# Two-layer selective-scan and mixture-of-experts model over 64 curve-ordered images

A Trainium2 kernel in raw Bass, and a series of changes to it. Each change is traced through the code, then its result is given.

The kernel takes 64 images in 32 units of two, 512 tokens each, and splits each unit's state scan into 48 blocks (16 state groups by 3 channel chunks). In a block the tensor engine replicates rows through `rep` and adds finished `drive` slots into the `y` banks, the scalar engine copies `rep` and makes decays by Exp, the Vector engine scans, and GpSimd multiplies `drive` by `bc_rep`. `PLAN` places steps of the previous unit (`POST`) and of the next one (`PRE`) between the blocks. Semaphore counts per unit, held by `Signal`, order the engines. The prologues prepare the constants once, counted by `loaded`, `setup_dve` (16) and `setup_act` (2).

## The inputs

The reference program's inputs, by name, type and shape:

~~~text
x: float32 [64, 3, 112, 112]
L0_tok_curve: int32 [256, 2]
L0_tok_proj_w: float32 [192, 3]
L0_tok_proj_b: float32 [192]
L0_attn_Win: float32 [768, 192]
L0_attn_conv_w: float32 [384, 1, 7]
L0_attn_conv_b: float32 [384]
L0_attn_Wx: float32 [448, 384]
L0_attn_A_log: float32 [384, 32]
L0_attn_D: float32 [384]
L0_attn_Wout: float32 [192, 384]
L0_attn_ln_g: float32 [192]
L0_attn_ln_b: float32 [192]
L0_ffn_weight: float32 [192, 192]
L1_attn_ln_g: float32 [192]
L1_attn_ln_b: float32 [192]
L1_attn_W_in: float32 [192, 384]
L1_attn_b_in: float32 [384]
L1_attn_W_conv: float32 [384, 1, 4]
L1_attn_b_conv: float32 [384]
L1_attn_W_xp: float32 [384, 208]
L1_attn_b_xp: float32 [208]
L1_attn_W_dt: float32 [384, 16]
L1_attn_b_dt: float32 [16]
L1_attn_W_us: float32 [16, 192]
L1_attn_b_us: float32 [192]
L1_attn_W_out: float32 [384, 192]
L1_attn_b_out: float32 [192]
L1_ffn_gate_weight: float32 [8, 192]
L1_ffn_gate_bias: float32 [8]
L1_ffn_w1: float32 [8, 128, 192]
L1_ffn_w2: float32 [8, 192, 128]
L1_ffn_w3: float32 [8, 128, 192]
L1_ffn_sw1: float32 [128, 192]
L1_ffn_sw2: float32 [192, 128]
L1_ffn_sw3: float32 [128, 192]
~~~

## The kernel

This version passes the check below. Parts that the changes do not touch are left out, as marked.

~~~python
import concourse.bass as bass
from concourse import mybir
from contextlib import ExitStack
import numpy as np
F32, BF16, I32 = mybir.dt.float32, mybir.dt.bfloat16, mybir.dt.int32
ALU, ACT, AX = mybir.AluOpType, mybir.ActivationFunctionType, mybir.AxisListType
IMAGES, CH, SIDE = 64, 3, 112
L, DM, DI, DS = 256, 192, 384, 32
TAPS0, TAPS1, N16 = 7, 4, 16
E, INTER = 8, 128
PAIR = 2
TOK = PAIR * L
UNITS = IMAGES // PAIR
TILES = TOK // 128
KC, KM = 96, DM // 96
CI = DI // 128
NG = 2
GROUPS = DS // NG
BLOCKS = GROUPS * CI
NA, NX = 2, 3
LAG = 2
ROUTE_OPS, SETUP_DVE, SETUP_ACT = 29, 16, 2
LOG_MAX = 88.0
PAD = TAPS0 - 1
EPS = 1e-5
BIG = 3.0e38
def columns(widths):
    at, start = {}, 0
    for name, w in widths:
        at[name] = (start, w)
        start += w
    return at, start
W128, N128 = columns([
    ("ident", 128), ("wx_bc", CI * 192), ("wx_d", CI * DI), ("wout", CI * DM), ("wo_x", 2 * DM),
    ("wxp", CI * DM), ("wsd", CI * 48), ("w2", (E + 1) * DM), ("a_log", CI * DS), ("cw0", CI * TAPS0),
    ("cb0", CI), ("dskip", CI), ("b_in", CI), ("cw1", CI * TAPS1), ("cb1", CI), ("part", 1), ("m1", 1),
    ("m2", 1), ("pw", CH * DM), ("pb", DM), ("gbias", E), ("ones", 128), ("b_out", DM), ("b_dt", 1),
    ("b_ds", 1), ("k", L), ("w_us", DM), ("lt4", 16), ("lt8", 64), ("half", TILES), ("eps", TILES)])
W96, N96 = columns([
    ("win", KM * 2 * DI), ("ffn", KM * DM), ("w_in", KM * DI), ("wo_y", KM * DM), ("gate", KM * E),
    ("w1", KM * (E + 1) * INTER), ("w3", KM * (E + 1) * INTER), ("g0", KM), ("b0", KM), ("g1", KM),
    ("b1", KM), ("by1", KM), ("by2", KM)])
POST = ["outproj", "res1", "norm1", "x1T", "ffn", "res2", "norm2", "prenorm", "xnT", "w_in", "conv1",
        "gate1", "xd", "dt", "decay", "states", "y1", "w_out", "res3", "norm3", "x3T", "gate", "route", "cwT"] + \
       [f"expert{e}" for e in range(E + 1)] + ["experts_end", "norm4"]
PRE = ["gather", "embed", "norm0", "x0T", "xz0", "xz1", "xz2", "xc_end", "bc", "bc_low", "delta0", "delta1", "delta2"]
def side_plan():
    plan = {b: [] for b in range(BLOCKS)}
    first, last = 3, BLOCKS - 4
    steps = [("post", s) for s in POST] + [("pre", s) for s in PRE]
    for n, s in enumerate(steps):
        plan[first + n * (last - first) // (len(steps) - 1)].append(s)
    return plan
PLAN = side_plan()
TAIL_BLOCK = 2
class Unit:
    def __init__(self, n, parity):
        self.n, self.parity = n, parity
        self.has_previous = not isinstance(n, int) or n > 0
    def nth(self, per_unit, k):
        return self.n * per_unit + k
    def before(self, per_unit, k):
        return self.n * per_unit + (k - per_unit)
def build(nc, x, curve, p128, p96, sel, sel_e, out, units=UNITS):
    ctx = ExitStack()
    with ctx:
        def sb(name, shape, dt=F32):
            return ctx.enter_context(nc.sbuf_tensor(name, shape, dt))
        def sem(name):
            return ctx.enter_context(nc.semaphore(name))
# ... lines 71 to 74 left out
        def p(name, rows=128, **dims):
            a, w = W128[name]
            v = w128[0:rows, a:a + w]
            return v.rearrange("p (a b) -> p a b", **dims) if dims else v
        def q(name, **dims):
            a, w = W96[name]
            v = w96[:, a:a + w]
            return v.rearrange("p (a b) -> p a b", **dims) if dims else v
        ident = p("ident")
        wx_bc, wx_d, wout = p("wx_bc", a=CI), p("wx_d", a=CI), p("wout", a=CI)
        wo_x, wxp, wsd, w2 = p("wo_x", a=2), p("wxp", a=CI), p("wsd", a=CI), p("w2", a=E + 1)
        a_neg, cw0, cb0, dskip = p("a_log", a=CI), p("cw0", a=CI), p("cb0"), p("dskip")
        b_in, cw1, cb1, part = p("b_in"), p("cw1", a=CI), p("cb1"), p("part", SIDE)
        m1, m2, pw, pb = p("m1", 96), p("m2", 96), p("pw", SIDE, a=CH), p("pb")
        gbias, ones, b_out, b_dt, b_ds = p("gbias"), p("ones", 1), p("b_out", 1), p("b_dt", N16), p("b_ds")
        ktab, w_us, lt4, lt8, half, eps = p("k", N16), p("w_us", N16), p("lt4", a=4), p("lt8", a=8), p("half"), p("eps")
        win, ffn_w, w_in, wo_y = q("win", a=KM), q("ffn", a=KM), q("w_in", a=KM), q("wo_y", a=KM)
        gate_w, w1, w3 = q("gate", a=KM), q("w1", a=KM), q("w3", a=KM)
        g0, b0, g1, b1, by1, by2 = (q(n) for n in ("g0", "b0", "g1", "b1", "by1", "by2"))
        decay = sb("decay", [128, NA, NG, TOK])
        drive = sb("drive", [128, NX, NG, TOK])
        bc_rep = sb("bc_rep", [128, 2, 2, NG, TOK])
# ... lines 97 to 102 left out
        xn = sb("xn", [128, TILES, DM])
        xT = sb("xT", [KC, KM, TOK])
        convin = sb("convin", [128, CI, PAIR, PAD + L])
        act1 = sb("act1", [128, CI, TOK])
        th = sb("th", [128, 3, TOK])
        stats, mv, rstd = sb("stats", [128, TILES, 6]), sb("mv", [128, TILES, 2]), sb("rstd", [128, TILES])
        spare = sb("spare", [128, 1])
        S = sb("S", [128, 7, TOK])
        gt_ = sb("gt_", [128, 308])
        cwT = sb("cwT", [3 * E, TOK], BF16)
        hb = sb("hb", [128, TILES * E], BF16)
        curve_i = S[0:SIDE, 0, :].bitcast(I32).rearrange("p (a n) -> p a n", a=2)
        masked = S[0:SIDE, 0:3, :]
# ... lines 116 to 125 left out
        y = [ctx.enter_context(nc.psum_tensor(f"y{c}", [128, TOK], F32)) for c in range(CI)]
        rep = ctx.enter_context(nc.psum_tensor("rep", [128, TOK], F32))
        T = [ctx.enter_context(nc.psum_tensor(f"T{c}", [128, TOK], F32)) for c in range(4)]
        def two(bank):
            return T[bank][:, 0:2 * DM].rearrange("p (a d) -> p a d", a=2)
        class Signal:
            def __init__(self, name, per_unit, step=1):
                self.sem, self.per_unit, self.step = sem(name), per_unit * step, step
            def of(self, unit, k=None):
                return self.sem, unit.nth(self.per_unit, self.per_unit if k is None else k * self.step)
            def before(self, unit):
                return self.sem, unit.nth(self.per_unit, 0)
        loaded, setup_act, setup_dve = sem("loaded"), sem("setup_act"), sem("setup_dve")
# ... lines 139 to 179 left out
        def run_units(eng, prologue, body, epilogue):
            prologue(Unit(0, 0))
            def one(n, parity):
                body(Unit(n, parity), Unit(n - 1, 1 - parity) if not isinstance(n, int) or n > 0 else None,
                     Unit(n + 1, 1 - parity) if not isinstance(n, int) or n < units - 1 else None)
            one(0, 0)
            one(1, 1)
            if units > 4:
                with eng.Fori(1, units // 2 - 1) as j:
                    one(j * 2, 0)
                    one(j * 2 + 1, 1)
            if units > 2:
                one(units - 2, 0)
                one(units - 1, 1)
            epilogue(Unit(units - 1, 1))
# ... lines 195 to 203 left out
        def rep_jobs(b):
            return [(i // NG, i % NG) for i in ((0, 1), (2,), (3,))[b % CI]]
        def rep_target(U, W, b):
            g = b // CI + 1
            return (U, g) if g < GROUPS else (W, 0)
# ... lines 209 to 225 left out
            def body(U, V, W):
                if W:
                    load_images(W)
                if V:
                    store(V)
# ... lines 231 to 233 left out
        def _(pe):
# ... lines 235 to 254 left out
                def step(V):
                    pe.wait_ge(*post_norm.of(V, TILES * norm))
                    transposes(src, (2, 3), post_tp)
# ... lines 258 to 302 left out
            def down(V, e):
# ... lines 304 to 310 left out
                last.then_inc(expert_down.sem, 1)
            def expert(e):
                def step(V, U, b):
                    if e == 0:
                        pe.wait_ge(*cwT_act.of(V))
                    else:
                        pe.wait_ge(*expert_hid.of(V, 2 * e - 1))
                    for i, w in ((0, w1), (1, w3)):
                        if i and e:
                            pe.wait_ge(*expert_hid.of(V, 2 * e))
                        for c in range(KM):
                            last = mm(T[i][:, :], w[:, c, e * INTER:(e + 1) * INTER], xT[:, c, :],
                                      start=(c == 0), stop=(c == KM - 1))
                        last.then_inc(expert_up.sem, 1)
                    if e < E:
                        if rep_reader[0]:
                            pe.wait_ge(*rep_reader[0])
                        elif U:
                            pe.wait_ge(*rep_out.of(*rep_done(U, b)))
                        mm(rep[:, :], sel_e_sb[:, e, :], cwT[:, :], start=True, stop=True).then_inc(crep_mm.sem, 1)
                        rep_reader[0] = crep_out.of(V, e + 1)
                    if e:
                        down(V, e - 1)
                return step
            def experts_end(V):
                down(V, E)
            def gather(W, V):
                pe.wait_ge(*img_in.of(W))
                if W.has_previous:
                    pe.wait_ge(*delta_dve.before(W))
                if V:
                    pe.wait_ge(*res_dve.of(V))
                for ch in range(CH):
                    for b in range(PAIR):
                        last = mm(T[ch][0:SIDE, b * L:(b + 1) * L], img[:, b * CH + ch, :], row_hot[:, :],
                                  start=True, stop=True)
                    last.then_inc(gather_pe.sem, 1)
            def embed(W):
                pe.wait_ge(*gather_dve.of(W))
                for k in range(TILES):
                    token_major(two((3, 0)[k // 2]), k, [(masked[:, ch, tok(k)], pw[:, ch, :]) for ch in range(CH)],
                                embed_pe)
            def x0T(W):
                pe.wait_ge(*pre_norm.of(W))
                transposes(xn, (2, 3), pre_tp)
            def xz(m):
                def step(W):
                    if m == 0:
                        pe.wait_ge(*pre_xT.of(W))
                    else:
                        pe.wait_ge(*xz_act.of(W, 3 * m - 1))
                        pe.wait_ge(*xz_dve.of(W, 9 * m - 1))
                    for i in range(2):
                        for c in range(KM):
                            last = mm(T[i][:, :], win[:, c, i * DI + m * 128:i * DI + (m + 1) * 128], xT[:, c, :],
                                      start=(c == 0), stop=(c == KM - 1))
                        last.then_inc(xz_pe.sem, 1)
                return step
            def bc(W):
                pe.wait_ge(*xz_dve.of(W))
                for i in range(2):
                    for c in range(CI):
                        last = mm(T[i][0:96, :], wx_bc[:, c, i * 96:(i + 1) * 96], xc[:, c, :],
                                  start=(c == 0), stop=(c == CI - 1))
                    last.then_inc(bc_pe.sem, 1)
            def delta_step(m):
                def step(W):
                    if m == 2:
                        pe.wait_ge(*bc_dve.of(W, 2))
                    bank = (2, 3, 0)[m]
                    for c in range(CI):
                        last = mm(T[bank][:, :], wx_d[:, c, m * 128:(m + 1) * 128], xc[:, c, :],
                                  start=(c == 0), stop=(c == CI - 1))
                    last.then_inc(delta_pe.sem, 1)
                return step
            post = {"outproj": outproj, "x1T": post_transpose(0, xs, 1), "ffn": ffn, "xnT": post_transpose(1, xn, 3),
# ... lines 387 to 389 left out
            pre = {"embed": embed, "x0T": x0T, "xz0": xz(0), "xz1": xz(1), "xz2": xz(2), "bc": bc,
                   "delta0": delta_step(0), "delta1": delta_step(1), "delta2": delta_step(2)}
            def replicate(unit, g, i, s):
                n = 4 * g + 2 * i + s
                if n == 0:
                    pe.wait_ge(*bc_dve.of(unit))
                if rep_reader[0]:
                    pe.wait_ge(*rep_reader[0])
                    rep_reader[0] = None
                elif n or unit.has_previous:
                    pe.wait_ge(*rep_out.of(unit, n))
                mm(rep[:, :], sel_sb[:, NG * g + s, :], bc_st[:, unit.parity, i, :], start=True,
                   stop=True).then_inc(rep_mm.sem, 1)
            def rep_done(U, b):
                return U, 4 * (b // CI + 1) + (2, 3, 4)[b % CI]
            def add_up(U, b):
                g, c = b // CI, b % CI
                if g == 0:
                    if U.has_previous:
                        pe.wait_ge(*gated.before(U))
                    mm(y[c][:, :], diag_d[:, c, :], xc[:, c, :], start=True, stop=False,
                       skip_group_check=True).then_inc(diag_in.sem, 1)
                pe.wait_ge(*weighted.of(U, b + 1))
                for s in range(NG):
                    last = mm(y[c][:, :], ident, drive[:, b % NX, s, :], start=False,
                              stop=(g == GROUPS - 1 and s == NG - 1), skip_group_check=True)
                last.then_inc(summed.sem, 1)
            def first_group(W):
                for i in range(2):
                    for s in range(NG):
                        replicate(W, 0, i, s)
            def prologue(W):
                pe.wait_ge(setup_dve, SETUP_DVE)
                pe.wait_ge(setup_act, SETUP_ACT)
                pe.wait_ge(loaded, 5 * 16)
                gather(W, None)
                for s in PRE:
                    if s in pre:
                        pre[s](W)
                first_group(W)
            def side(kind, s, U, V, W, b):
                if kind == "post" and V:
                    if s in experts:
                        experts[s](V, U, b)
                    elif s in post:
                        post[s](V)
                if kind == "pre" and W:
                    if s == "gather":
                        gather(W, V)
                    elif s in pre:
                        pre[s](W)
            def body(U, V, W):
                for b in range(BLOCKS):
                    unit, g = rep_target(U, W, b)
                    if unit:
                        for i, s in rep_jobs(b):
                            replicate(unit, g, i, s)
                    if b >= LAG:
                        add_up(U, b - LAG)
                    elif V:
                        add_up(V, BLOCKS + b - LAG)
                    for kind, s in PLAN[b]:
                        side(kind, s, U, V, W, b)
            def epilogue(V):
                for b in range(BLOCKS - LAG, BLOCKS):
                    add_up(V, b)
                rep_reader[0] = rep_out.of(V)
                for s in POST:
                    side("post", s, None, V, None, 0)
            run_units(pe, prologue, body, epilogue)
        @block.scalar
        def _(act):
            f = nc.scalar.activation
            def post_evacuate(n, scale=None, bias=None):
                def step(V):
                    for c in range(KM):
                        act.wait_ge(*post_tp.of(V, KM * n + c + 1))
                        if scale is None:
                            f(xT[:, c, :], T[2 + c][0:KC, :], ACT.Copy).then_inc(post_xT.sem, 1)
                        else:
                            f(xT[:, c, :], T[2 + c][0:KC, :], ACT.Identity, scale=scale[:, c:c + 1],
                              bias=bias[:, c:c + 1]).then_inc(post_xT.sem, 1)
                return step
            def w_in_step(V):
                for m in range(CI):
                    act.wait_ge(*w_in_pe.of(V, m + 1))
                    f(convin[:, m, :, PAD:], halves(T[m][:, :]), ACT.Identity,
                      bias=b_in[:, m:m + 1]).then_inc(w_in_act.sem, 1)
            def conv1(V):
                for m in range(CI):
                    act.wait_ge(*conv1_dve.of(V, CI * (TAPS1 - 1) + m + 1))
                    f(th[:, m, :], act1[:, m, :], ACT.Tanh).then_inc(conv1_act.sem, 1)
            def xd(V):
                act.wait_ge(*xd_pe.of(V))
                f(s_e, T[3][0:N16, :], ACT.Abs, bias=b_dt).then_inc(xd_act.sem, 1)
                f(s_x, T[3][0:N16, :], ACT.Identity, bias=b_dt).then_inc(xd_act.sem, 1)
                f(s_ds, T[3][32:48, :], ACT.Identity, bias=b_ds[32:48, :]).then_inc(xd_act.sem, 1)
                act.wait_ge(*xd_act.of(V, 1))
                f(s_e, s_e, ACT.Exp, scale=-1.0).then_inc(xd_act.sem, 1)
                act.wait_ge(*xd_act.of(V, 4))
                f(s_dt, s_e, ACT.Ln, bias=1.0).then_inc(xd_act.sem, 1)
            def decay_step(V):
# ... lines 492 to 498 left out
                f(s_k, s_k, ACT.Tanh, scale=0.5).then_inc(decay_act.sem, 1)
            def y1(V):
                for c in range(KM):
                    act.wait_ge(*y1_pe.of(V, c + 1))
                    f(y1T[:, c, :], T[c][0:KC, :], ACT.Identity, bias=by1[:, c:c + 1]).then_inc(y1_act.sem, 1)
            def gate(V):
                act.wait_ge(*gate_pe.of(V))
                f(r_score, T[0][:, 0:TILES * E], ACT.Tanh, scale=0.5).then_inc(gate_act.sem, 1)
            def cw_transpose(V):
                act.wait_ge(*cwT_pe.of(V))
                f(cwT[:, :], T[0][0:3 * E, :], ACT.Copy).then_inc(cwT_act.sem, 1)
            def expert(e):
                def step(V):
                    act.wait_ge(*expert_up.of(V, 2 * e + 1))
                    f(th[:, e % 3, :], T[0][:, :], ACT.Tanh).then_inc(expert_tanh.sem, 1)
                    if e < E:
                        act.wait_ge(*crep_mm.of(V, e + 1))
                        if e >= 2:
                            act.wait_ge(*expert_scaled.of(V, e - 1))
                        f(crep[:, e % 2, :], rep[:, :], ACT.Copy).then_inc(crep_out.sem, 1)
                return step
            def x0T(W):
                for c in range(KM):
                    act.wait_ge(*pre_tp.of(W, c + 1))
# ... lines 523 to 527 left out
            def xz(m):
                def step(W):
                    act.wait_ge(*xz_pe.of(W, 2 * m + 1))
                    f(convin[:, m, :, PAD:], halves(T[0][:, :]), ACT.Copy).then_inc(xz_act.sem, 1)
                    act.wait_ge(*xz_pe.of(W, 2 * m + 2))
                    f(th[:, 0, :], T[1][:, :], ACT.Tanh).then_inc(xz_act.sem, 1)
                    tanh_xc(W, m)
                return step
            def bc(W):
                for i in range(2):
                    act.wait_ge(*bc_pe.of(W, i + 1))
                    f(hi16[:, i, :], T[i][0:96, :], ACT.Copy).then_inc(bc_act.sem, 1)
            def bc_low(W):
                for i in range(2):
                    act.wait_ge(*bc_dve.of(W, i + 1))
                    f(hi16[:, i, :], low[:, i, :], ACT.Copy).then_inc(bc_act.sem, 1)
            def delta_step(m):
                def step(W):
                    bank, r = (2, 3, 0)[m], m % 2
                    act.wait_ge(*delta_pe.of(W, m + 1))
                    if m == 2:
                        act.wait_ge(*delta_dve.of(W, 2))
                    f(soft[:, r, 0, :], T[bank][:, :], ACT.Abs).then_inc(delta_act.sem, 1)
                    act.wait_ge(*delta_act.of(W, 3 * m + 1))
                    f(soft[:, r, 0, :], soft[:, r, 0, :], ACT.Exp, scale=-1.0).then_inc(delta_act.sem, 1)
                    act.wait_ge(*delta_act.of(W, 3 * m + 2))
                    f(soft[:, r, 1, :], soft[:, r, 0, :], ACT.Ln, bias=1.0).then_inc(delta_act.sem, 1)
# ... lines 555 to 558 left out
            pre = {"x0T": x0T, "xz0": xz(0), "xz1": xz(1), "xz2": xz(2), "bc": bc, "bc_low": bc_low,
                   "delta0": delta_step(0), "delta1": delta_step(1), "delta2": delta_step(2)}
            def copy_rep(unit, g, i, s):
                n = 4 * g + 2 * i + s
                act.wait_ge(*rep_mm.of(unit, n + 1))
                if g >= 2 or unit.has_previous:
                    act.wait_ge(*weighted.of(unit, CI * (g - 1)))
                f(bc_rep[:, g % 2, i, s, :], rep[:, :], ACT.Copy).then_inc(rep_out.sem, 1)
            def decays(U, b):
# ... lines 568 to 572 left out
                for s in range(NG):
                    n = NG * g + s
                    last = f(halves(decay[:, b % NA, s, :])[:, :, 1:], halves(delta[:, U.parity, c, :])[:, :, 1:],
                             ACT.Exp, scale=a_neg[:, c, n:n + 1])
                last.then_inc(decay_ready.sem, 1)
            def prologue(W):
                act.wait_ge(loaded, 5 * 16)
                al = w128[:, W128["a_log"][0]:W128["a_log"][0] + CI * DS]
                act.wait_ge(setup_dve, 3)
                f(al, al, ACT.Exp).then_inc(setup_act, 1)
                fw = w96[:, W96["ffn"][0]:W96["ffn"][0] + KM * DM]
                f(fw, fw, ACT.Sign).then_inc(setup_act, 1)
                act.wait_ge(setup_dve, SETUP_DVE)
                for s in PRE:
                    if s in pre:
                        pre[s](W)
                for i in range(2):
                    for s in range(NG):
                        copy_rep(W, 0, i, s)
            def body(U, V, W):
                for b in range(BLOCKS):
                    decays(U, b)
                    unit, g = rep_target(U, W, b)
                    if unit:
                        for i, s in rep_jobs(b):
                            copy_rep(unit, g, i, s)
                    for kind, s in PLAN[b]:
                        if kind == "post" and V and s in post:
                            post[s](V)
                        if kind == "pre" and W and s in pre:
                            pre[s](W)
            def epilogue(V):
                for s in POST:
                    if s in post:
                        post[s](V)
            run_units(act, prologue, body, epilogue)
        @block.vector
        def _(dve):
            v = nc.vector
            def norm_stats(unit, src, stat, before):
                for k in range(TILES):
                    v.bn_stats(stats[:, k, :], src[:, k, :]).then_inc(stat.sem, 1)
                dve.wait_ge(*stat.of(unit, before + TILES))
                v.memset(spare[:, :], 0.0)
                for k in range(TILES):
                    v.bn_aggr(mv[:, k, :], stats[:, k, :]).then_inc(stat.sem, 1)
            def norm_apply(unit, dst, src, rst, norm, n):
                dve.wait_ge(*rst.of(unit, 2 * n + 2))
                for k in range(TILES):
                    v.tensor_scalar(dst[:, k, :], src[:, k, :], mv[:, k, 0:1], rstd[:, k:k + 1], ALU.subtract,
                                    ALU.mult).then_inc(norm.sem, 1)
            def res1(V):
                if V.has_previous:
                    dve.wait_ge(*out_done.before(V))
                for b in range(2):
                    dve.wait_ge(*outproj_pe.of(V, b + 1))
# ... lines 629 to 631 left out
                norm_stats(V, xs, post_stats, 0)
            def residual(n, pe_signal, bank, stat):
                def step(V):
                    for b in range(2):
                        dve.wait_ge(*pe_signal.of(V, b + 1 if pe_signal is not expert_down else None))
                        v.tensor_tensor(xs[:, 2 * b:2 * b + 2, :], xs[:, 2 * b:2 * b + 2, :], two(bank + b),
                                        ALU.add).then_inc(res_dve.sem, 1)
                    dve.wait_ge(*res_dve.of(V, 2 * n))
                    norm_stats(V, xs, post_stats, 8 * stat)
                return step
            def norm(n, dst):
                def step(V):
                    norm_apply(V, dst, xs, post_rstd, post_norm, n)
                    if n == 1:
                        dve.wait_ge(*post_norm.of(V, 2 * TILES))
                        norm_stats(V, xs, post_stats, 16)
                return step
            def conv1(V):
                for t in range(TAPS1):
                    for m in range(CI):
# ... lines 652 to 657 left out
                        else:
                            dve.wait_ge(*conv1_dve.of(V, CI * (t - 1) + m + 1))
                            v.scalar_tensor_tensor(halves(act1[:, m, :]), src, w, halves(act1[:, m, :]), ALU.mult,
                                                   ALU.add).then_inc(conv1_dve.sem, 1)
            def gate1(V):
                for m in range(CI):
                    dve.wait_ge(*conv1_act.of(V, m + 1))
                    v.scalar_tensor_tensor(act1[:, m, :], th[:, m, :], 1.0, act1[:, m, :], ALU.add,
                                           ALU.mult).then_inc(conv1_dve.sem, 1)
            def dt_step(V):
                dve.wait_ge(*xd_act.of(V))
                v.memset(halves(s_az)[:, :, 0:1], 0.0).then_inc(dt_dve.sem, 1)
                v.scalar_tensor_tensor(s_dt, s_e, 0.69, s_dt, ALU.mult, ALU.max).then_inc(dt_dve.sem, 1)
                dve.wait_ge(*dt_dve.of(V, 2))
                v.scalar_tensor_tensor(s_dt, s_x, 0.0, s_dt, ALU.max, ALU.add).then_inc(dt_dve.sem, 1)
                dve.wait_ge(*dt_dve.of(V, 3))
                v.tensor_tensor(halves(s_k), halves(s_dt), twice(ktab), ALU.mult).then_inc(dt_dve.sem, 1)
            def states_step(V):
                n = [0]
# ... lines 677 to 691 left out
            def route(V):
# ... lines 693 to 699 left out
                G = E // 2
# ... lines 701 to 739 left out
                def step(V):
                    dve.wait_ge(*expert_tanh.of(V, e + 1))
                    if e >= 2:
                        dve.wait_ge(*expert_down.of(V, e - 1))
                    v.scalar_tensor_tensor(hid[:, e % 2, :], th[:, e % 3, :], 1.0, T[0][:, :], ALU.add,
                                           ALU.mult).then_inc(expert_hid.sem, 1)
                    dve.wait_ge(*expert_up.of(V, 2 * e + 2))
                    dve.wait_ge(*expert_hid.of(V, 2 * e + 1))
                    v.tensor_tensor(hid[:, e % 2, :], hid[:, e % 2, :], T[1][:, :],
                                    ALU.mult).then_inc(expert_hid.sem, 1)
# ... lines 750 to 755 left out
            def embed(W):
                for b in range(2):
                    dve.wait_ge(*embed_pe.of(W, b + 1))
                    v.tensor_tensor(h0[:, W.parity, 2 * b:2 * b + 2, :], two((3, 0)[b]),
                                    pb.unsqueeze(1).broadcast_to([128, 2, DM]), ALU.add).then_inc(embed_dve.sem, 1)
                dve.wait_ge(*embed_dve.of(W))
                norm_stats(W, h0[:, W.parity], pre_stats, 0)
            def norm0(W):
                norm_apply(W, xn, h0[:, W.parity], pre_rstd, pre_norm, 0)
            def xc_gate(W, m):
# ... lines 766 to 768 left out
            def xz(m):
                def step(W):
                    if m:
                        xc_gate(W, m - 1)
                    elif W.has_previous:
                        dve.wait_ge(*diag_in.before(W))
                        dve.wait_ge(*delta_pool.before(W))
                    n = 9 * m
                    dve.wait_ge(*xz_act.of(W, 3 * m + 1))
                    for t in range(TAPS0):
                        src, w = convin[:, m, :, t:t + L], cw0[:, m, t:t + 1]
                        if t == 0:
                            v.tensor_scalar(halves(xc[:, m, :]), src, w, cb0[:, m:m + 1], ALU.mult,
                                            ALU.add).then_inc(xz_dve.sem, 1)
                        else:
                            dve.wait_ge(*xz_dve.of(W, n + t))
                            v.scalar_tensor_tensor(halves(xc[:, m, :]), src, w, halves(xc[:, m, :]), ALU.mult,
                                                   ALU.add).then_inc(xz_dve.sem, 1)
                    dve.wait_ge(*xz_act.of(W, 3 * m + 2))
                    v.scalar_tensor_tensor(gz[:, W.parity, m, :], th[:, 0, :], 1.0, T[1][:, :], ALU.add,
                                           ALU.mult).then_inc(xz_dve.sem, 1)
                return step
            def xc_end(W):
                xc_gate(W, CI - 1)
            def bc(W):
                for i in range(2):
                    dve.wait_ge(*bc_act.of(W, i + 1))
                    v.scalar_tensor_tensor(low[:, i, :], hi16[:, i, :], m1, T[i][0:96, :], ALU.mult,
                                           ALU.add).then_inc(bc_dve.sem, 1)
            def bc_low(W):
                for i in range(2):
                    dve.wait_ge(*bc_act.of(W, i + 3))
                    v.scalar_tensor_tensor(bc_st[:, W.parity, i, :], hi16[:, i, :], m2, low[:, i, :], ALU.mult,
                                           ALU.add).then_inc(bc_dve.sem, 1)
            def delta_step(m):
                def step(W):
                    bank, r = (2, 3, 0)[m], m % 2
                    dve.wait_ge(*delta_act.of(W, 3 * m + 3))
                    v.scalar_tensor_tensor(soft[:, r, 1, :], soft[:, r, 0, :], 0.69, soft[:, r, 1, :], ALU.mult,
                                           ALU.max).then_inc(delta_dve.sem, 1)
                    dve.wait_ge(*delta_dve.of(W, 2 * m + 1))
                    v.scalar_tensor_tensor(delta[:, W.parity, m, :], T[bank][:, :], 0.0, soft[:, r, 1, :], ALU.max,
                                           ALU.add).then_inc(delta_dve.sem, 1)
# ... lines 812 to 838 left out
            def tail(V):
                for c in range(CI):
                    dve.wait_ge(*summed.of(V, BLOCKS - CI + c + 1))
                    v.tensor_tensor(act1[:, c, :], y[c][:, :], gz[:, V.parity, c, :],
                                    ALU.mult).then_inc(gated.sem, 1)
            def prologue(W):
                n = [0]
                def setup(ins):
                    n[0] += 1
                    ins.then_inc(setup_dve, 1)
                setup(v.memset(decay[:, :, :, :], 0.0))
                setup(v.memset(convin[:, :, :, :], 0.0))
                dve.wait_ge(loaded, 5 * 16)
                al = w128[:, W128["a_log"][0]:W128["a_log"][0] + CI * DS]
                setup(v.tensor_scalar(al, al, LOG_MAX, None, ALU.min))
                setup(v.tensor_scalar(row_hot[:, :], curve_i[:, 1, :], part, None, ALU.is_equal))
                setup(v.tensor_scalar(col_hot[:, :], curve_i[:, 0, :], part, None, ALU.is_equal))
                for name, w in (("cw0", CI * TAPS0), ("cb0", CI), ("cw1", CI * TAPS1), ("cb1", CI)):
                    ap = w128[:, W128[name][0]:W128[name][0] + w]
                    setup(v.tensor_scalar(ap, ap, 0.5, None, ALU.mult))
                setup(v.tensor_scalar(win[:, :, DI:], win[:, :, DI:], 0.5, None, ALU.mult))
                setup(v.tensor_scalar(w1, w1, 0.5, None, ALU.mult))
                setup(v.tensor_tensor(by1, by1, by2, ALU.add))
                for c in range(CI):
                    setup(v.tensor_scalar(diag_d[:, c, :], ident, dskip[:, c:c + 1], None, ALU.mult))
                dve.wait_ge(setup_act, 1)
                setup(v.tensor_scalar(al, al, -1.0, None, ALU.mult))
                assert n[0] == SETUP_DVE
                dve.wait_ge(setup_dve, SETUP_DVE)
                for s in PRE:
                    if s in pre:
                        pre[s](W)
            def body(U, V, W):
                for b in range(BLOCKS):
                    scan(U, b)
                    if b == TAIL_BLOCK and V:
                        tail(V)
                    for kind, s in PLAN[b]:
                        if kind == "post" and V and s in post:
                            post[s](V)
                        if kind == "pre" and W and s in pre:
                            pre[s](W)
            def epilogue(V):
                tail(V)
                for s in POST:
                    if s in post:
                        post[s](V)
            run_units(dve, prologue, body, epilogue)
        @block.gpsimd
        def _(pool):
            g_ = nc.gpsimd
            def rstd_step(n, stat, rst):
                def step(unit):
                    pool.wait_ge(*stat.of(unit, 8 * (n + 1)))
                    g_.tensor_tensor(rstd[:, :], mv[:, :, 1], eps, ALU.add).then_inc(rst.sem, 1)
                    pool.wait_ge(*rst.of(unit, 2 * n + 1))
                    g_.tensor_tensor(rstd[:, :], rstd[:, :], half, ALU.pow).then_inc(rst.sem, 1)
                return step
            def expert(e):
                def step(V):
                    pool.wait_ge(*expert_hid.of(V, 2 * e + 2))
                    pool.wait_ge(*crep_out.of(V, e + 1))
                    g_.tensor_tensor(hid[:, e % 2, :], hid[:, e % 2, :], crep[:, e % 2, :],
                                     ALU.mult).then_inc(expert_scaled.sem, 1)
                return step
            def delta_step(m):
                def step(W):
                    pool.wait_ge(*delta_dve.of(W, 2 * m + 2))
                    g_.tensor_tensor(du[:, W.parity, m, :], delta[:, W.parity, m, :], xc[:, m, :],
                                     ALU.mult).then_inc(delta_pool.sem, 1)
# ... lines 909 to 923 left out
            def weigh(U, b):
                pool.wait_ge(*scanned.of(U, b + 1))
                pool.wait_ge(*rep_out.of(U, 4 * (b // CI) + 4))
                g_.tensor_tensor(drive[:, b % NX], drive[:, b % NX], bc_rep[:, (b // CI) % 2, 1],
                                 ALU.mult).then_inc(weighted.sem, 1)
            def prologue(W):
                pool.wait_ge(setup_dve, SETUP_DVE)
                for s in PRE:
                    if s in pre:
                        pre[s](W)
            def body(U, V, W):
                for b in range(BLOCKS):
                    if b + 1 < BLOCKS and on_pool(b + 1):
                        drive_block(U, b + 1)
                    weigh(U, b)
                    for kind, s in PLAN[b]:
                        if kind == "post" and V and s in post:
                            post[s](V)
                        if kind == "pre" and W and s in pre:
                            pre[s](W)
            def epilogue(V):
                for s in POST:
                    if s in post:
                        post[s](V)
            run_units(pool, prologue, body, epilogue)
def pack(parts, layout, width, rows):
    packed = np.zeros((rows, width), np.float32)
    for name, a in parts.items():
        start, w = layout[name]
        a = a.reshape(a.shape[0], -1)
        assert a.shape[1] == w, (name, a.shape, w)
        packed[:a.shape[0], start:start + w] = a
    return packed
def chunks(w, rows):
    return w.reshape(w.shape[0] // rows, rows, -1).transpose(1, 0, 2)
def per_channel(a, rows):
    return a.reshape(a.shape[0] // rows, rows, -1).transpose(1, 0, 2)
def layout(i):
    wx = i["L0_attn_Wx"].T
    bc = np.concatenate([wx[:, 0:DS]] * 3 + [wx[:, DS:2 * DS]] * 3, axis=1)
    wo = i["L1_attn_W_out"]
    wo_x = np.zeros((256, DM), np.float32)
    wo_x[64:128] = wo[DM:256]
    wo_x[128:256] = wo[256:384]
    wsd = np.zeros((DI, 48), np.float32)
    wsd[:, 0:N16] = i["L1_attn_W_dt"]
    wsd[:, 32:48] = i["L1_attn_W_xp"][:, DM:]
    up = lambda w, s: np.concatenate([w, s[None]], 0).transpose(2, 0, 1).reshape(DM, -1)
    w2 = np.concatenate([i["L1_ffn_w2"], i["L1_ffn_sw2"][None]], 0).transpose(2, 0, 1)
    third = np.arange(96) // DS
    b_ds = np.zeros((48, 1), np.float32)
    b_ds[32:48, 0] = i["L1_attn_b_xp"][DM:]
    earlier = lambda n: np.tril(np.ones((n, n), np.float32), -1)
    rows = lambda a, n: np.broadcast_to(np.asarray(a, np.float32).reshape(1, -1), (n, np.asarray(a).size))
    p128 = pack({
        "ident": np.eye(128), "wx_bc": chunks(bc, 128), "wx_d": chunks(wx[:, 2 * DS:], 128),
        "wout": chunks(i["L0_attn_Wout"].T, 128), "wo_x": chunks(wo_x, 128),
        "wxp": chunks(i["L1_attn_W_xp"][:, 0:DM], 128), "wsd": chunks(wsd, 128), "w2": w2,
        "a_log": per_channel(i["L0_attn_A_log"], 128), "cw0": per_channel(i["L0_attn_conv_w"][:, 0], 128),
        "cb0": per_channel(i["L0_attn_conv_b"], 128), "dskip": per_channel(i["L0_attn_D"], 128),
        "b_in": per_channel(i["L1_attn_b_in"], 128), "cw1": per_channel(i["L1_attn_W_conv"][:, 0], 128),
        "cb1": per_channel(i["L1_attn_b_conv"], 128), "part": np.arange(128)[:, None],
        "m1": np.where(third >= 1, -1, 0)[:, None], "m2": np.where(third >= 2, -1, 0)[:, None],
        "pw": rows(i["L0_tok_proj_w"].T, SIDE), "pb": rows(i["L0_tok_proj_b"], 128),
        "gbias": rows(i["L1_ffn_gate_bias"], 128), "ones": np.ones((1, 128)), "b_out": i["L1_attn_b_out"][None],
        "b_dt": i["L1_attn_b_dt"][:, None], "b_ds": b_ds, "k": rows(np.arange(L - 1, -1, -1), N16),
        "w_us": i["L1_attn_W_us"], "lt4": rows(earlier(4), 128), "lt8": rows(earlier(8), 128),
        "half": np.full((128, TILES), -0.5), "eps": np.full((128, TILES), EPS)}, W128, N128, 128)
    p96 = pack({
        "win": chunks(i["L0_attn_Win"].T, KC), "ffn": chunks(i["L0_ffn_weight"].T, KC),
        "w_in": chunks(i["L1_attn_W_in"], KC), "wo_y": chunks(wo[0:DM], KC),
        "gate": chunks(i["L1_ffn_gate_weight"].T, KC), "w1": chunks(up(i["L1_ffn_w1"], i["L1_ffn_sw1"]), KC),
        "w3": chunks(up(i["L1_ffn_w3"], i["L1_ffn_sw3"]), KC), "g0": per_channel(i["L0_attn_ln_g"], KC),
        "b0": per_channel(i["L0_attn_ln_b"], KC), "g1": per_channel(i["L1_attn_ln_g"], KC),
        "b1": per_channel(i["L1_attn_ln_b"], KC), "by1": per_channel(i["L1_attn_b_xp"][0:DM], KC),
        "by2": per_channel(i["L1_attn_b_us"], KC)}, W96, N96, KC)
    bf = _mybir_np(BF16)
    one_of = lambda n: np.repeat(np.tile(np.eye(n, dtype=np.float32), (3, 1)), 128, axis=1).astype(bf)
    return {"x": i["x"].reshape(IMAGES * CH, SIDE, SIDE), "curve": np.ascontiguousarray(i["L0_tok_curve"].T),
            "p128": p128, "p96": p96, "sel": one_of(DS), "sel_e": one_of(E)}
def _mybir_np(dt):
    return mybir.dt.np(dt)
def program(arrays, units=UNITS):
    import concourse.bacc as bacc
    nc = bacc.Bacc("TRN2", target_bir_lowering=False, num_devices=1)
    aps = [nc.dram_tensor(f"in_{n}", a.shape, mybir.dt.from_np(a.dtype), kind="ExternalInput").ap()
           for n, a in arrays.items()]
    out = nc.dram_tensor("result", (IMAGES * L, DM), F32, kind="ExternalOutput").ap()
    build(nc, *aps, out, units=units)
    return nc
def kernel(**inputs):
    from concourse.bass_utils import run_bass_kernel_spmd
    arrays = layout({k: np.asarray(a) for k, a in inputs.items()})
    nc = program(arrays)
    got = run_bass_kernel_spmd(nc, [{f"in_{n}": a for n, a in arrays.items()}], core_ids=[0])
    return got.results[0]["result"].reshape(IMAGES, L, DM)
~~~

## The check

Each version is built for the chip and then run in the instruction-level simulator with its race detector on. The run must end, and the outputs must be finite and agree with the reference within bounds. A version can fail by a data race (a PSUM bank conflict among them), a semaphore race, a deadlock, NaN or inf, wrong values, a read of memory that it has not written, or a refusal by the build. The simulator fills memory that was never written with NaN and refuses most reads of bytes that still belong to an earlier tile.

## Change 1, to the kernel above

~~~diff
--- before.py
+++ after.py
@@ -35,7 +35,7 @@
     ("wxp", CI * DM), ("wsd", CI * 48), ("w2", (E + 1) * DM), ("a_log", CI * DS), ("cw0", CI * TAPS0),
     ("cb0", CI), ("dskip", CI), ("b_in", CI), ("cw1", CI * TAPS1), ("cb1", CI), ("part", 1), ("m1", 1),
     ("m2", 1), ("pw", CH * DM), ("pb", DM), ("gbias", E), ("ones", 128), ("b_out", DM), ("b_dt", 1),
-    ("b_ds", 1), ("k", L), ("w_us", DM), ("lt4", 16), ("lt8", 64), ("half", TILES), ("eps", TILES)])
+    ("b_ds", 1), ("k", L), ("w_us", DM), ("lt4", 16), ("lt8", 64), ("half", TILES)])
 W96, N96 = columns([
     ("win", KM * 2 * DI), ("ffn", KM * DM), ("w_in", KM * DI), ("wo_y", KM * DM), ("gate", KM * E),
     ("w1", KM * (E + 1) * INTER), ("w3", KM * (E + 1) * INTER), ("g0", KM), ("b0", KM), ("g1", KM),
@@ -87,7 +87,7 @@
         b_in, cw1, cb1, part = p("b_in"), p("cw1", a=CI), p("cb1"), p("part", SIDE)
         m1, m2, pw, pb = p("m1", 96), p("m2", 96), p("pw", SIDE, a=CH), p("pb")
         gbias, ones, b_out, b_dt, b_ds = p("gbias"), p("ones", 1), p("b_out", 1), p("b_dt", N16), p("b_ds")
-        ktab, w_us, lt4, lt8, half, eps = p("k", N16), p("w_us", N16), p("lt4", a=4), p("lt8", a=8), p("half"), p("eps")
+        ktab, w_us, lt4, lt8, half = p("k", N16), p("w_us", N16), p("lt4", a=4), p("lt8", a=8), p("half")
         win, ffn_w, w_in, wo_y = q("win", a=KM), q("ffn", a=KM), q("w_in", a=KM), q("wo_y", a=KM)
         gate_w, w1, w3 = q("gate", a=KM), q("w1", a=KM), q("w3", a=KM)
         g0, b0, g1, b1, by1, by2 = (q(n) for n in ("g0", "b0", "g1", "b1", "by1", "by2"))
@@ -106,7 +106,6 @@
         act1 = sb("act1", [128, CI, TOK])
         th = sb("th", [128, 3, TOK])
         stats, mv, rstd = sb("stats", [128, TILES, 6]), sb("mv", [128, TILES, 2]), sb("rstd", [128, TILES])
-        spare = sb("spare", [128, 1])
         S = sb("S", [128, 7, TOK])
         gt_ = sb("gt_", [128, 308])
         cwT = sb("cwT", [3 * E, TOK], BF16)
@@ -612,9 +611,8 @@
             def norm_stats(unit, src, stat, before):
                 for k in range(TILES):
                     v.bn_stats(stats[:, k, :], src[:, k, :]).then_inc(stat.sem, 1)
-                dve.wait_ge(*stat.of(unit, before + TILES))
-                v.memset(spare[:, :], 0.0)
                 for k in range(TILES):
+                    dve.wait_ge(*stat.of(unit, before + k + 1))
                     v.bn_aggr(mv[:, k, :], stats[:, k, :]).then_inc(stat.sem, 1)
             def norm_apply(unit, dst, src, rst, norm, n):
                 dve.wait_ge(*rst.of(unit, 2 * n + 2))
@@ -862,7 +860,8 @@
                 for c in range(CI):
                     setup(v.tensor_scalar(diag_d[:, c, :], ident, dskip[:, c:c + 1], None, ALU.mult))
                 dve.wait_ge(setup_act, 1)
-                setup(v.tensor_scalar(al, al, -1.0, None, ALU.mult))
+                al = w128[:, W128["a_log"][0]:W128["a_log"][0] + CI * DS]
+                setup(v.tensor_scalar(al, al, -1.0, -BIG, ALU.mult, ALU.max))
                 assert n[0] == SETUP_DVE
                 dve.wait_ge(setup_dve, SETUP_DVE)
                 for s in PRE:
@@ -890,7 +889,7 @@
             def rstd_step(n, stat, rst):
                 def step(unit):
                     pool.wait_ge(*stat.of(unit, 8 * (n + 1)))
-                    g_.tensor_tensor(rstd[:, :], mv[:, :, 1], eps, ALU.add).then_inc(rst.sem, 1)
+                    g_.tensor_scalar(rstd[:, :], mv[:, :, 1], EPS, None, ALU.add).then_inc(rst.sem, 1)
                     pool.wait_ge(*rst.of(unit, 2 * n + 1))
                     g_.tensor_tensor(rstd[:, :], rstd[:, :], half, ALU.pow).then_inc(rst.sem, 1)
                 return step
@@ -988,7 +987,7 @@
         "gbias": rows(i["L1_ffn_gate_bias"], 128), "ones": np.ones((1, 128)), "b_out": i["L1_attn_b_out"][None],
         "b_dt": i["L1_attn_b_dt"][:, None], "b_ds": b_ds, "k": rows(np.arange(L - 1, -1, -1), N16),
         "w_us": i["L1_attn_W_us"], "lt4": rows(earlier(4), 128), "lt8": rows(earlier(8), 128),
-        "half": np.full((128, TILES), -0.5), "eps": np.full((128, TILES), EPS)}, W128, N128, 128)
+        "half": np.full((128, TILES), -0.5)}, W128, N128, 128)
     p96 = pack({
         "win": chunks(i["L0_attn_Win"].T, KC), "ffn": chunks(i["L0_ffn_weight"].T, KC),
         "w_in": chunks(i["L1_attn_W_in"], KC), "wo_y": chunks(wo[0:DM], KC),
~~~

The change drops the `eps` table and `spare` memset, makes `EPS` an immediate, gives each `bn_aggr` its own wait, and bounds `al` below by `-BIG`. Two things are to be checked: whether `before + k + 1` on `stat` guarantees that `stats[:, k, :]` has landed before `bn_aggr` reads it, and whether `W128`, `p` and `pack` agree on the columns once `eps` is gone.

In `norm_stats` the four `bn_stats` take `stat.sem` from `before` to `before + 4`, and the four `bn_aggr` take it on to `before + 8`. All are Vector instructions in that order. The Trainium skill's page "PSUM — Partial Sum Buffer" states that VectorE's queue is strict FIFO and that an increment attached to an engine instruction fires on its completion. A count of `before + k + 1` therefore includes the `bn_stats` that wrote `stats[:, k, :]`, the only slice `bn_aggr` k reads.

`eps` was the last entry of `W128`, so dropping it lowers `N128` by `TILES` = 4 and moves no other start. `p` slices by `W128[name]`, and `pack` walks `parts.items()`, which loses the same name. `rstd_step` now adds `EPS`, the value the table held.

The last setup call is still one instruction behind `dve.wait_ge(setup_act, 1)`, so 16 calls remain. `LOG_MAX` holds the Exp to about 1.65e38, and the maximum with -3.0e38 returns every product unchanged.

Verdict: it passes the check.

Result: the version passed the check.

## Change 2, to the kernel above

~~~diff
--- before.py
+++ after.py
@@ -578,7 +578,6 @@
             def prologue(W):
                 act.wait_ge(loaded, 5 * 16)
                 al = w128[:, W128["a_log"][0]:W128["a_log"][0] + CI * DS]
-                act.wait_ge(setup_dve, 3)
                 f(al, al, ACT.Exp).then_inc(setup_act, 1)
                 fw = w96[:, W96["ffn"][0]:W96["ffn"][0] + KM * DM]
                 f(fw, fw, ACT.Sign).then_inc(setup_act, 1)
~~~

The change removes the scalar engine's wait for `setup_dve` to reach 3 before its in-place `Exp` on `al`. Two things are to be checked: whether the Vector engine's `LOG_MAX` minimum on `al` is ordered before that `Exp` by a remaining wait, and whether the later multiply by -1.0 is ordered after the `Exp` by `setup_act`.

On the Vector engine `setup` counts the `decay` memset as 1, the `convin` memset as 2 and the `LOG_MAX` minimum as 3. That minimum rewrites the `CI * DS` = 96 `a_log` columns of `w128` in place after `dve.wait_ge(loaded, 5 * 16)`. The scalar engine's `f(al, al, ACT.Exp)` reads and rewrites the same columns, and only `act.wait_ge(loaded, 5 * 16)` now stands before it. Its next wait, `act.wait_ge(setup_dve, SETUP_DVE)`, comes after the Exp and the Sign. The Trainium skill's page "Trainium Architecture — The Big Picture" says that engines run in parallel and synchronize only through semaphores. Nothing orders the minimum's write before the Exp's read, which is a data race. The Exp can read unclamped columns, and a late minimum can cap an exponential at 88.

The multiply by -1.0 follows `dve.wait_ge(setup_act, 1)`, and the first `setup_act` increment is the Exp's, so this place holds. It orders only what comes after the Exp and leaves the first pair unordered.

Verdict: it fails with a data race.

Result: the version failed with a data race.

~~~text
RaceCondition: Single-core race (core 0)
READ(w128) without proper synchronization with prior op WRITE(w128) which is DVE instruction #3, but this READ is only synchronized with DVE instructions through #0.
Prior Instruction I-7825 : DVE TensorScalarPtr wait:S[loaded]>=80 out=[dt.float32@w128_set+5264:[[7042, 128], [1, 96]]] in=[dt.float32@w128_set+5264:[[7042, 128], [1, 96]], 88] op0=AluOpType.min reverse0=False op1=AluOpType.bypass reverse1=False apply_transpose=False is_tensor_scalar_addr=False is_scalar_tensor_tensor=False is_tensor_tensor_scan=False negate_second_output=False  update:S[setup_dve]++1
Current Instruction I-4224 : ACT Activation wait:S[loaded]>=80 out=[dt.float32@w128_set+5264:[[7042, 128], [1, 96]]] in=[dt.float32@w128_set+5264:[[7042, 128], [1, 96]], 0, 1, 0] func=ActivationFunctionType.Exp  update:S[setup_act]++1
~~~

## Change 3, to the kernel above

~~~diff
--- before.py
+++ after.py
@@ -890,7 +890,7 @@
             def rstd_step(n, stat, rst):
                 def step(unit):
                     pool.wait_ge(*stat.of(unit, 8 * (n + 1)))
-                    g_.tensor_tensor(rstd[:, :], mv[:, :, 1], eps, ALU.add).then_inc(rst.sem, 1)
+                    g_.tensor_scalar(rstd[:, :], mv[:, :, 1], EPS, None, ALU.add).then_inc(rst.sem, 1)
                     pool.wait_ge(*rst.of(unit, 2 * n + 1))
                     g_.tensor_tensor(rstd[:, :], rstd[:, :], half, ALU.pow).then_inc(rst.sem, 1)
                 return step
@@ -988,7 +988,7 @@
         "gbias": rows(i["L1_ffn_gate_bias"], 128), "ones": np.ones((1, 128)), "b_out": i["L1_attn_b_out"][None],
         "b_dt": i["L1_attn_b_dt"][:, None], "b_ds": b_ds, "k": rows(np.arange(L - 1, -1, -1), N16),
         "w_us": i["L1_attn_W_us"], "lt4": rows(earlier(4), 128), "lt8": rows(earlier(8), 128),
-        "half": np.full((128, TILES), -0.5), "eps": np.full((128, TILES), EPS)}, W128, N128, 128)
+        "half": np.full((128, TILES), -0.5)}, W128, N128, 128)
     p96 = pack({
         "win": chunks(i["L0_attn_Win"].T, KC), "ffn": chunks(i["L0_ffn_weight"].T, KC),
         "w_in": chunks(i["L1_attn_W_in"], KC), "wo_y": chunks(wo[0:DM], KC),
~~~

The change adds `EPS` to the variance as an immediate through `tensor_scalar` on GpSimd and stops packing `eps` into `p128`, while `W128` keeps its columns. Two things are to be checked: whether the `tensor_scalar` yields the same sum in `rstd` under the same `stat` and `rst` waits, and whether `pack` accepts the missing part with no remaining reader of the `eps` columns.

`rstd_step` starts with `pool.wait_ge(*stat.of(unit, 8 * (n + 1)))`, which covers four `bn_stats` and four `bn_aggr` for each of n + 1 norms. It then fills the `TILES` = 4 columns of `rstd` from `mv[:, :, 1]`. The old second operand was a table holding `EPS` in every column; the new one is the immediate `EPS`, with `None` as the second scalar and `ALU.add` as the operation. Each element is the same variance plus 1e-5. Both tiles are in SBUF, which GpSimd reaches. The instruction still adds one to `rst.sem`, so the `pow` behind `2 * n + 1` and `norm_apply` behind `2 * n + 2` find their counts.

`pack` begins with `np.zeros((rows, width), np.float32)` and loops over `parts.items()`. A name that the layout has and `parts` lacks meets no assertion and leaves zeros in its four columns. `W128` and `N128` are untouched, so every other start stays and `p("eps")` still slices columns that exist. The operand that read them in `rstd_step` is the one the diff replaced, and no other printed line reads `eps`.

Verdict: it passes the check.

Result: the version passed the check.

## Change 4, on top of change 1

~~~diff
--- before.py
+++ after.py
@@ -577,7 +577,6 @@
             def prologue(W):
                 act.wait_ge(loaded, 5 * 16)
                 al = w128[:, W128["a_log"][0]:W128["a_log"][0] + CI * DS]
-                act.wait_ge(setup_dve, 3)
                 f(al, al, ACT.Exp).then_inc(setup_act, 1)
                 fw = w96[:, W96["ffn"][0]:W96["ffn"][0] + KM * DM]
                 f(fw, fw, ACT.Sign).then_inc(setup_act, 1)
@@ -860,8 +859,7 @@
                 for c in range(CI):
                     setup(v.tensor_scalar(diag_d[:, c, :], ident, dskip[:, c:c + 1], None, ALU.mult))
                 dve.wait_ge(setup_act, 1)
-                al = w128[:, W128["a_log"][0]:W128["a_log"][0] + CI * DS]
-                setup(v.tensor_scalar(al, al, -1.0, -BIG, ALU.mult, ALU.max))
+                setup(v.tensor_scalar(al, al, -1.0, None, ALU.mult))
                 assert n[0] == SETUP_DVE
                 dve.wait_ge(setup_dve, SETUP_DVE)
                 for s in PRE:
~~~

The change removes the scalar engine's `setup_dve` wait before `Exp` on `al`, and the `-BIG` maximum and repeated `al` assignment in the Vector prologue. Two things are to be checked: whether the `LOG_MAX` minimum on `al` is ordered before the `Exp` that rewrites it, and whether the final multiply leaves `a_neg` finite without the `-BIG` maximum.

Two engines rewrite the 96 columns of `w128` that `al` names. The Vector prologue does so with `setup(v.tensor_scalar(al, al, LOG_MAX, None, ALU.min))`, its third `setup` call after the memsets of `decay` and `convin`. The scalar prologue does so with `f(al, al, ACT.Exp)`. In the version it starts from, `act.wait_ge(setup_dve, 3)` tied the Exp to that third increment. Now, in front of these two instructions, each engine has only its own wait for `loaded` at 80, a count the minimum does not raise. `act.wait_ge(setup_dve, SETUP_DVE)` stands after the Exp and the Sign in the scalar stream. The Exp's read and the minimum's write are unordered, which is a data race.

The final multiply stays behind `dve.wait_ge(setup_act, 1)`, and `al` is still bound by the assignment above the minimum. On columns held to 88.0 the Exp gives no more than about 1.65e38, so the negated product is finite and the `-BIG` maximum cut nothing. That bound needs the minimum to come first, which the removed wait enforced.

Verdict: it fails with a data race.

Result: the version failed with a data race.

~~~text
RaceCondition: Single-core race (core 0)
READ(w128) without proper synchronization with prior op WRITE(w128) which is DVE instruction #3, but this READ is only synchronized with DVE instructions through #0.
Prior Instruction I-7825 : DVE TensorScalarPtr wait:S[loaded]>=80 out=[dt.float32@w128_set+5264:[[7038, 128], [1, 96]]] in=[dt.float32@w128_set+5264:[[7038, 128], [1, 96]], 88] op0=AluOpType.min reverse0=False op1=AluOpType.bypass reverse1=False apply_transpose=False is_tensor_scalar_addr=False is_scalar_tensor_tensor=False is_tensor_tensor_scan=False negate_second_output=False  update:S[setup_dve]++1
Current Instruction I-4224 : ACT Activation wait:S[loaded]>=80 out=[dt.float32@w128_set+5264:[[7038, 128], [1, 96]]] in=[dt.float32@w128_set+5264:[[7038, 128], [1, 96]], 0, 1, 0] func=ActivationFunctionType.Exp  update:S[setup_act]++1
~~~

## Change 5, to the kernel above

~~~diff
--- before.py
+++ after.py
@@ -612,9 +612,8 @@
             def norm_stats(unit, src, stat, before):
                 for k in range(TILES):
                     v.bn_stats(stats[:, k, :], src[:, k, :]).then_inc(stat.sem, 1)
-                dve.wait_ge(*stat.of(unit, before + TILES))
-                v.memset(spare[:, :], 0.0)
                 for k in range(TILES):
+                    dve.wait_ge(*stat.of(unit, before + k + 1))
                     v.bn_aggr(mv[:, k, :], stats[:, k, :]).then_inc(stat.sem, 1)
             def norm_apply(unit, dst, src, rst, norm, n):
                 dve.wait_ge(*rst.of(unit, 2 * n + 2))
~~~

The change removes the single wait and the `spare` memset between `bn_stats` and `bn_aggr`, and makes each `bn_aggr` wait for its own tile's count. Two things are to be checked: whether `stat` reaching `before + k + 1` means that `stats[:, k, :]` is visible to `bn_aggr`, and whether each norm still adds the eight increments that `rstd_step` and `before` assume.

`bn_stats` for tile k writes `stats[:, k, :]` and adds one to `stat.sem`, so the four of them carry the count from `before` to `before + 4`. `bn_aggr` k reads only that slice and now follows `dve.wait_ge(*stat.of(unit, before + k + 1))`. The Trainium skill's page "VectorE: DVE Perf Modes" says that the drain between Vector instructions does not make a read after a write safe, and that a semaphore does. The queue is strict FIFO and each increment fires on completion, so the counts arrive in program order. `before + k + 1` is reached only when `bn_stats` k is complete; for k = 3 that is `before + 4`, ahead of any `bn_aggr` increment. The removed memset wrote only `spare`, outside `stats` and `mv`.

Each norm still issues four `bn_stats` and four `bn_aggr`, each with one increment; the memset had no `then_inc`. That is eight per norm. `rstd_step` waits for `8 * (n + 1)`, and the callers pass 0, `8 * stat` and 16, so every target is still met.

Verdict: it passes the check.

Result: the version passed the check.
